# A change to a kernel

A Trainium2 kernel in raw Bass. Each change is traced through the code before it is run; then its result is given, and at the end why.

## The inputs

From the reference program:

~~~python
kernel_name = 'mk_adj_resnorm_d1_adj_r2_9d6381'
_drawn_inputs = setup_inputs
def setup_inputs(seed: int=0):
    np.random.seed(seed)
    _w = jnp.asarray
    def _rec_inputs():
        import jax
        import jax.numpy as jnp
        _gk = jax.random.key(seed)
        x = -0.0005207 + 1.001 * jax.random.normal(jax.random.fold_in(_gk, 1), (4096, 128), jnp.float32)
        _w = (1.0 + jnp.arange(4096, dtype=jnp.float32)) ** (-0.5)
        _w = _w / _w.mean()
        _pij = jnp.clip(0.000488281 * _w[:, None] * _w[None, :], 0.0, 1.0)
        _a = jax.random.uniform(jax.random.fold_in(_gk, 2), (4096, 4096)) < _pij
        _a = jnp.logical_or(_a, jnp.eye(4096, dtype=bool))
        _af = _a.astype(jnp.float32)
        _af = _af * jax.random.uniform(jax.random.fold_in(_gk, 3), (4096, 4096), jnp.float32, 0.05, 1)
        adj = _af
        return (x, adj)
    x, adj = _rec_inputs()
    def _L0_gnn_setup():
        import jax, jax.numpy as jnp
        import numpy as np
        N = 4096
        D = 128
        L = 3
        def _cxin_conv(x, a, eps, W, b):
            ax = a @ x
            h = ax + (1.0 + eps[0]) * ax
            for i in range(L):
                h = jax.nn.relu(h @ W[i].T + b[i])
            return h
        key = jax.random.key(seed)
        ks = jax.random.split(key, 8)
        s = 1.0 / np.sqrt(D)
        return {'x1': jax.random.normal(ks[0], (N, D), jnp.float32), 'x2': jax.random.normal(ks[1], (N, D), jnp.float32), 'G1': jax.random.uniform(ks[2], (N, N), jnp.float32), 'G2': jax.random.uniform(ks[3], (N, N), jnp.float32), 'eps1': jnp.zeros((1,), jnp.float32), 'eps2': jnp.zeros((1,), jnp.float32), 'W1': jax.random.normal(ks[4], (L, D, D), jnp.float32) * s, 'b1': jnp.zeros((L, D), jnp.float32), 'W2': jax.random.normal(ks[5], (L, D, D), jnp.float32) * s, 'b2': jnp.zeros((L, D), jnp.float32), 'Wm': jax.random.normal(ks[6], (D, 2 * D), jnp.float32) * (1.0 / np.sqrt(2 * D)), 'bm': jnp.zeros((D,), jnp.float32)}
    _L0_gnn_all = _L0_gnn_setup()
    _L0_gnn_in = {k: v for k, v in _L0_gnn_all.items() if k in ('x2', 'eps1', 'eps2', 'W1', 'b1', 'W2', 'b2', 'Wm', 'bm')}
    del _L0_gnn_all
    return {'x': x, 'adj': adj, 'L0_gnn_x2': _L0_gnn_in['x2'], 'L0_gnn_eps1': _L0_gnn_in['eps1'], 'L0_gnn_eps2': _L0_gnn_in['eps2'], 'L0_gnn_W1': _L0_gnn_in['W1'], 'L0_gnn_b1': _L0_gnn_in['b1'], 'L0_gnn_W2': _L0_gnn_in['W2'], 'L0_gnn_b2': _L0_gnn_in['b2'], 'L0_gnn_Wm': _L0_gnn_in['Wm'], 'L0_gnn_bm': _L0_gnn_in['bm']}
def setup_inputs(seed=0):
    import zlib
    import numpy as np
    out = dict(_drawn_inputs(seed))
    spreads = {'L0_gnn_b1': (0.0, 0.1), 'L0_gnn_b2': (0.0, 0.1), 'L0_gnn_bm': (0.0, 0.1)}
    factors = {}
    for name, (base, spread) in spreads.items():
        noise = np.random.default_rng([zlib.crc32(name.encode()), seed]).standard_normal(out[name].shape)
        drawn = base * np.exp(spread * noise) if base else spread * noise
        out[name] = jnp.asarray(drawn.astype(out[name].dtype))
    for name, factor in factors.items():
        out[name] = (out[name] * factor).astype(out[name].dtype)
    return out
~~~

## The kernel

This version passes the check below.

~~~python
from contextlib import ExitStack
import concourse.bass as bass
from concourse import mybir
ALU = mybir.AluOpType
ACT = mybir.ActivationFunctionType
F32 = mybir.dt.float32
F32R = mybir.dt.float32r
P = 128
N = 4096
D = 128
LAYERS = 3
T = N // P
COLS = 512
HALF = COLS // 2
CHUNKS = N // COLS
LAST = CHUNKS - 1
TILES = COLS // P
GSLOTS = 2
GROUPS = T // GSLOTS
GCOLS = GSLOTS * COLS
RING = 8
LOADS = 4
XSLOTS = 4
XPIECES = T // XSLOTS
XCOLS = XSLOTS * D
XPG = XSLOTS // GSLOTS
EPS = 1e-5
NW = 2 * LAYERS + 2
STAGES = LAYERS + 1
LAGS = [3] * GROUPS
FIRST_LAGS = [0] * 13 + [1, 2, 3]
LAST_LAGS = [3] * 12 + [4, 5, 6, 6]
BY_SLOT = 3
NORM_STEP = 13
EARLY = (4, 2, 0)
WARM = 9
FILL = (3, 0, 2)
TAIL = ([(0, 0, None), (0, 1, None), (0, 2, None), (1, 0, 0), (1, 0, 1), (0, 3, None)]
        + [(1, n, half) for n in range(1, STAGES) for half in range(2)])
def columns(half):
    return slice(0, COLS) if half is None else slice(half * HALF, (half + 1) * HALF)
def tiles_of(half):
    cols = columns(half)
    return slice(cols.start // P, cols.stop // P)
def count(m, per_chunk, n, half):
    return m * per_chunk + (n + 1 if half is None else 2 * n + half + 1)
def build(nc, x1, x2, adj, wts, bias, eps, bm, out):
    with ExitStack() as ctx:
        def sb(name, shape, dt=F32):
            return ctx.enter_context(nc.sbuf_tensor(name, shape, dt))
        def pb(name):
            return ctx.enter_context(nc.psum_tensor(name, [P, COLS], F32))
        def sem(name):
            return ctx.enter_context(nc.semaphore(name))
        x1_sb = sb("x1_sb", [P, T * D])
        x2_in = sb("x2_in", [P, 2, XCOLS])
        x_hi = sb("x_hi", [P, 2, T * D], F32R)
        x_lo = sb("x_lo", [P, 2, T * D], F32R)
        a_in = sb("a_in", [P, LOADS, GCOLS])
        a_hi = sb("a_hi", [P, RING, GCOLS], F32R)
        a_lo = sb("a_lo", [P, RING, GCOLS], F32R)
        w_in = sb("w_in", [P, NW, D])
        w_hi = sb("w_hi", [P, NW, D], F32R)
        w_lo = sb("w_lo", [P, NW, D], F32R)
        bias_sb = sb("bias_sb", [P, 2 * LAYERS])
        eps_sb = sb("eps_sb", [P, 2])
        gain = sb("gain", [P, 2])
        bm_sb = sb("bm_sb", [P, 1])
        ident = sb("ident", [P, P])
        ln_eps = sb("ln_eps", [P, 1])
        zeros = sb("zeros", [P, COLS], F32R)
        h = sb("h", [P, 2, COLS])
        h_hi = sb("h_hi", [P, 2, COLS], F32R)
        h_lo = sb("h_lo", [P, 2, COLS], F32R)
        merged_sb = sb("merged_sb", [P, COLS])
        y = sb("y", [P, COLS])
        stats = sb("stats", [P, TILES, 6])
        mv = sb("mv", [P, TILES, 2])
        std = sb("std", [P, TILES])
        rstd = sb("rstd", [P, TILES])
        normed = sb("normed", [P, COLS])
        acc = [pb(f"acc{b}") for b in range(2)]
        mlp = [pb(f"mlp{b}") for b in range(2)]
        merged = pb("merged")
        turned = pb("turned")
        spare = pb("spare")
        mlp2_half = [mlp[1], spare]
        merged_half = [merged, mlp[0]]
        turned_half = [turned, acc[0]]
        a_loaded = [sem(f"a_loaded{s}") for s in range(LOADS)]
        first_loaded = [sem(f"first_loaded{g}") for g in range(BY_SLOT)]
        x_loaded = [[sem(f"x{b + 1}_loaded{s}") for s in range(2)] for b in range(2)]
        w_loaded = sem("w_loaded")
        small_loaded = sem("small_loaded")
        first_hi_ready = sem("first_hi_ready")
        first_lo_ready = sem("first_lo_ready")
        a_hi_ready = sem("a_hi_ready")
        a_lo_ready = sem("a_lo_ready")
        x_hi_ready = sem("x_hi_ready")
        x_lo_ready = sem("x_lo_ready")
        w_hi_ready = sem("w_hi_ready")
        w_lo_ready = sem("w_lo_ready")
        zeros_ready = sem("zeros_ready")
        gain_ready = sem("gain_ready")
        ln_eps_ready = sem("ln_eps_ready")
        ident_zero = sem("ident_zero")
        ident_ready = sem("ident_ready")
        acc1_done = sem("acc1_done")
        group_used = sem("group_used")
        layer_done = [sem(f"layer_done{b}") for b in range(2)]
        h_ready = [sem(f"h_ready{b}") for b in range(2)]
        h_hi_ready = [sem(f"h_hi_ready{b}") for b in range(2)]
        h_lo_ready = [sem(f"h_lo_ready{b}") for b in range(2)]
        merge_done = sem("merge_done")
        merged_ready = sem("merged_ready")
        turn_done = sem("turn_done")
        y_ready = sem("y_ready")
        stats_ready = sem("stats_ready")
        var_ready = sem("var_ready")
        std_ready = sem("std_ready")
        rstd_ready = sem("rstd_ready")
        norm_ready = sem("norm_ready")
        stored = sem("stored")
        normed_free = sem("normed_free")
        last_stored = sem("last_stored")
        adj_rows = adj.rearrange("c g p n -> (c g p) n")
        x_pieces = [x.rearrange("(p j t) d -> j p (t d)", p=P, j=XPIECES) for x in (x1, x2)]
        out_chunks = out.rearrange("(p c t) d -> p c (t d)", p=P, c=CHUNKS)
        block = ctx.enter_context(nc.Block())
        @block.sync
        def _(sp):
            def load_group(c, g):
                if isinstance(c, int) and c == 0:
                    if g >= LOADS:
                        sp.wait_ge(a_lo_ready, g - LOADS + 1)
                else:
                    sp.wait_ge(a_lo_ready, c * GROUPS + (g - LOADS + 1))
                sp.dma_start(a_in[:, g % LOADS, :],
                             adj_rows[bass.ds((c * GROUPS + g) * P, P), :]).then_inc(a_loaded[g % LOADS], 16)
            def load_x(j, b):
                if j >= 2:
                    sp.wait_ge(x_lo_ready, 2 * (j - 2) + b + 1)
                dst = x1_sb[:, j * XCOLS:(j + 1) * XCOLS] if b == 0 else x2_in[:, j % 2, :]
                sp.dma_start(dst, x_pieces[b][j]).then_inc(x_loaded[b][j % 2], 16)
            load_x(0, 0)
            for g in range(GROUPS):
                if g < BY_SLOT:
                    for u, loaded in ((0, first_loaded[g]), (1, a_loaded[g])):
                        cols = slice(u * COLS, (u + 1) * COLS)
                        sp.dma_start(a_in[:, g, cols], adj_rows[g * P:(g + 1) * P, cols]).then_inc(loaded, 16)
                else:
                    load_group(0, g)
                if g == 0:
                    load_x(0, 1)
                if (g + 1) % XPG == 0 and (g + 1) // XPG < XPIECES:
                    load_x((g + 1) // XPG, 0)
                    load_x((g + 1) // XPG, 1)
                if g == 12:
                    sp.dma_start(w_in[:, :, :], wts).then_inc(w_loaded, 16)
            with sp.Fori(1, CHUNKS) as c:
                for g in range(GROUPS):
                    load_group(c, g)
            for half in range(2):
                sp.wait_ge(norm_ready, LAST * TILES + tiles_of(half).stop)
                sp.dma_start(out_chunks[:, LAST, columns(half)], normed[:, columns(half)]).then_inc(last_stored, 16)
            sp.wait_ge(last_stored, 32)
        @block.gpsimd
        def _(pool):
            pool.dma_start(bias_sb[:, :], bias).then_inc(small_loaded, 16)
            pool.dma_start(eps_sb[:, :], eps.to_broadcast([P, 2])).then_inc(small_loaded, 16)
            pool.dma_start(bm_sb[:, :], bm).then_inc(small_loaded, 16)
            nc.gpsimd.memset(ln_eps[:, :], EPS).then_inc(ln_eps_ready, 1)
            nc.gpsimd.memset(ident[:, :], 0.0).then_inc(ident_zero, 1)
            pool.wait_ge(ident_zero, 1)
            nc.gpsimd.affine_select(out=ident[:, :], in_=ident[:, :], compare_op=ALU.not_equal, fill=1.0,
                                    base=0, pattern=[[-1, P]], channel_multiplier=1).then_inc(ident_ready, 1)
            pool.sem_inc(normed_free, 1)
            with pool.Fori(0, LAST) as m:
                pool.wait_ge(norm_ready, (m + 1) * TILES)
                pool.dma_start(out_chunks[:, bass.ds(m, 1), :], normed[:, :]).then_inc(stored, 16)
                pool.wait_ge(stored, (m + 1) * 16)
                pool.sem_inc(normed_free, 1)
        @block.tensor
        def _(pe):
            def accumulate(b, c, g):
                first = isinstance(c, int) and c == 0
                if first:
                    if b == 0 and g >= BY_SLOT:
                        pe.wait_ge(a_lo_ready, g + 1)
                    if g % XPG == 0:
                        pe.wait_ge(x_lo_ready, 2 * (g // XPG) + b + 1)
                else:
                    if b == 0 and g % 2 == 0:
                        pe.wait_ge(a_lo_ready, c * GROUPS + g + 2)
                    if g == 0:
                        pe.wait_ge(h_ready[b], (c - 1) * STAGES + 1)
                s = g % RING
                for u in range(GSLOTS):
                    t = g * GSLOTS + u
                    if first and b == 0 and g < BY_SLOT:
                        pe.wait_ge(a_lo_ready if u else first_lo_ready, g + 1)
                    xh = x_hi[:, b, t * D:(t + 1) * D]
                    xl = x_lo[:, b, t * D:(t + 1) * D]
                    ah = a_hi[:, s, u * COLS:(u + 1) * COLS]
                    al = a_lo[:, s, u * COLS:(u + 1) * COLS]
                    nc.tensor.matmul(acc[b][:, :], xh, ah, start=(t == 0), stop=False)
                    nc.tensor.matmul(acc[b][:, :], xh, al, start=False, stop=False)
                    last = nc.tensor.matmul(acc[b][:, :], xl, ah, start=False, stop=(t == T - 1))
                return last
            def weigh(bank, k, b, start, stop, half=None):
                cols = columns(half)
                hh, hl, o = h_hi[:, b, cols], h_lo[:, b, cols], bank[:, cols]
                nc.tensor.matmul(o, w_hi[:, k, :], hh, start=start, stop=False)
                nc.tensor.matmul(o, w_hi[:, k, :], hl, start=False, stop=False)
                return nc.tensor.matmul(o, w_lo[:, k, :], hh, start=False, stop=stop)
            def layer(b, m, l, half=None):
                pe.wait_ge(h_lo_ready[b], count(m, STAGES, l, half))
                bank = mlp[b] if half is None else mlp2_half[half]
                weigh(bank, b * LAYERS + l, b, True, True, half).then_inc(layer_done[b], 1)
            def merge(b, m, half=None):
                pe.wait_ge(h_lo_ready[b], count(m, STAGES, LAYERS, half if b else None))
                bank = merged if half is None else merged_half[half]
                last = weigh(bank, 2 * LAYERS + b, b, b == 0, b == 1, half)
                if b == 1:
                    last.then_inc(merge_done, 1)
            def turn(m, half=None):
                pe.wait_ge(merged_ready, count(m, 1, 0, half))
                bank = turned if half is None else turned_half[half]
                cols = columns(half)
                for j in range(cols.start, cols.stop, P):
                    last = nc.tensor.transpose(bank[:, j:j + P], merged_sb[:, j:j + P], ident[:, :])
                last.then_inc(turn_done, 1)
            def mlp_step(m, s):
                if 2 <= s < 2 + 2 * LAYERS:
                    layer((s - 2) % 2, m, (s - 2) // 2)
                if s == 9:
                    merge(0, m)
                    merge(1, m)
                if s == 11:
                    turn(m)
            def chunk(c, m, lags, after=lambda left: None):
                behind = 0
                for s in range(GROUPS):
                    last = accumulate(0, c, s)
                    if s == GROUPS - 1:
                        last.then_inc(acc1_done, 1)
                    while behind <= s - lags[s]:
                        accumulate(1, c, behind).then_inc(group_used, 1)
                        behind += 1
                    if m is not None:
                        mlp_step(m, s)
                for g in range(behind, GROUPS):
                    accumulate(1, c, g).then_inc(group_used, 1)
                    after(GROUPS - 1 - g)
            def early_layers(left):
                if left in EARLY:
                    layer(0, LAST, EARLY.index(left))
            def keep_warm(bank, times):
                for _ in range(times):
                    nc.tensor.matmul(bank[:, :], zeros[:, 0:P], zeros[:, :], start=True, stop=True)
            pe.wait_ge(zeros_ready, 1)
            keep_warm(spare, WARM)
            chunk(0, None, FIRST_LAGS)
            pe.wait_ge(w_lo_ready, 1)
            pe.wait_ge(ident_ready, 1)
            with pe.Fori(1, LAST) as c:
                chunk(c, c - 1, LAGS)
            chunk(LAST, LAST - 1, LAST_LAGS, early_layers)
            for l in range(LAYERS):
                if l == LAYERS - 1:
                    merge(0, LAST, 0)
                    merge(0, LAST, 1)
                for half in range(2):
                    layer(1, LAST, l, half)
                keep_warm(acc[1], FILL[l])
            for half in range(2):
                merge(1, LAST, half)
            for half in range(2):
                turn(LAST, half)
        @block.scalar
        def _(act):
            def x_high(j, b):
                act.wait_ge(x_loaded[b][j % 2], 16 * (j // 2 + 1))
                src = x1_sb[:, j * XCOLS:(j + 1) * XCOLS] if b == 0 else x2_in[:, j % 2, :]
                nc.scalar.copy(x_hi[:, b, j * XCOLS:(j + 1) * XCOLS], src).then_inc(x_hi_ready, 1)
            def a_high(c, g):
                s = g % RING
                if isinstance(c, int) and c == 0 and g < BY_SLOT:
                    for u, loaded, ready in ((0, first_loaded[g], first_hi_ready), (1, a_loaded[g], a_hi_ready)):
                        cols = slice(u * COLS, (u + 1) * COLS)
                        act.wait_ge(loaded, 16)
                        nc.scalar.copy(a_hi[:, s, cols], a_in[:, g, cols]).then_inc(ready, 1)
                    return
                act.wait_ge(a_loaded[g % LOADS], c * (16 * GROUPS // LOADS) + 16 * (g // LOADS + 1))
                if not (isinstance(c, int) and c == 0) or g >= RING:
                    act.wait_ge(group_used, c * GROUPS + (g - RING + 1))
                nc.scalar.copy(a_hi[:, s, :], a_in[:, g % LOADS, :]).then_inc(a_hi_ready, 1)
            def take_acc(b, m, half=None):
                if b == 0:
                    act.wait_ge(acc1_done, m + 1)
                else:
                    act.wait_ge(group_used, (m + 1) * GROUPS)
                cols = columns(half)
                nc.scalar.activation(h[:, b, cols], acc[b][:, cols], ACT.Copy,
                                     scale=gain[:, b:b + 1]).then_inc(h_ready[b], 1)
            def take_layer(b, m, l, half=None):
                act.wait_ge(layer_done[b], count(m, LAYERS, l, half))
                k = b * LAYERS + l
                cols = columns(half)
                bank = mlp[b] if half is None else mlp2_half[half]
                nc.scalar.activation(h[:, b, cols], bank[:, cols], ACT.Relu,
                                     bias=bias_sb[:, k:k + 1]).then_inc(h_ready[b], 1)
            def take_merged(m, half=None):
                act.wait_ge(merge_done, count(m, 1, 0, half))
                cols = columns(half)
                bank = merged if half is None else merged_half[half]
                nc.scalar.activation(merged_sb[:, cols], bank[:, cols], ACT.Identity,
                                     bias=bm_sb[:, 0:1]).then_inc(merged_ready, 1)
            def deviation(m, half=None):
                tiles = tiles_of(half)
                act.wait_ge(var_ready, m * TILES + tiles.stop)
                nc.scalar.activation(std[:, tiles], mv[:, tiles, 1], ACT.Sqrt,
                                     bias=ln_eps[:, 0:1]).then_inc(std_ready, 1)
            def mlp_step(m, g):
                if g == 1:
                    take_acc(0, m)
                if g == 3:
                    take_acc(1, m)
                if 4 <= g < 4 + 2 * LAYERS:
                    take_layer((g - 4) % 2, m, (g - 4) // 2)
                if g == 11:
                    take_merged(m)
                if g == NORM_STEP + 2:
                    deviation(m)
            for g in range(GROUPS):
                if g % XPG == 0:
                    x_high(g // XPG, 0)
                a_high(0, g)
                if g % XPG == 0:
                    x_high(g // XPG, 1)
                if g == 14:
                    act.wait_ge(w_loaded, 16)
                    nc.scalar.copy(w_hi[:, :, :], w_in[:, :, :]).then_inc(w_hi_ready, 1)
            act.wait_ge(ln_eps_ready, 1)
            act.wait_ge(gain_ready, 1)
            with act.Fori(1, LAST) as c:
                for g in range(GROUPS):
                    a_high(c, g)
                    mlp_step(c - 1, g)
            for g in range(GROUPS):
                a_high(LAST, g)
                if g < NORM_STEP:
                    mlp_step(LAST - 1, g)
            for b, n, half in TAIL:
                if (b, n) == (0, 2):
                    deviation(LAST - 1)
                if n == 0:
                    take_acc(b, LAST, half)
                else:
                    take_layer(b, LAST, n - 1, half)
            for half in range(2):
                take_merged(LAST, half)
            for half in range(2):
                deviation(LAST, half)
        @block.vector
        def _(dve):
            def x_low(j, b):
                dve.wait_ge(x_hi_ready, 2 * j + b + 1)
                cols = slice(j * XCOLS, (j + 1) * XCOLS)
                src = x1_sb[:, cols] if b == 0 else x2_in[:, j % 2, :]
                nc.vector.tensor_tensor(x_lo[:, b, cols], src, x_hi[:, b, cols].bitcast(F32),
                                        ALU.subtract).then_inc(x_lo_ready, 1)
            def a_low(c, g):
                s = g % RING
                if isinstance(c, int) and c == 0 and g < BY_SLOT:
                    for u, hi, ready in ((0, first_hi_ready, first_lo_ready), (1, a_hi_ready, a_lo_ready)):
                        cols = slice(u * COLS, (u + 1) * COLS)
                        dve.wait_ge(hi, g + 1)
                        nc.vector.tensor_tensor(a_lo[:, s, cols], a_in[:, g, cols], a_hi[:, s, cols].bitcast(F32),
                                                ALU.subtract).then_inc(ready, 1)
                    return
                dve.wait_ge(a_hi_ready, c * GROUPS + g + 1)
                nc.vector.tensor_tensor(a_lo[:, s, :], a_in[:, g % LOADS, :], a_hi[:, s, :].bitcast(F32),
                                        ALU.subtract).then_inc(a_lo_ready, 1)
            def split_h(b, m, n, half=None):
                cols = columns(half)
                done = count(m, STAGES, n, half)
                dve.wait_ge(h_ready[b], done)
                nc.vector.tensor_copy(h_hi[:, b, cols], h[:, b, cols]).then_inc(h_hi_ready[b], 1)
                dve.wait_ge(h_hi_ready[b], done)
                nc.vector.tensor_tensor(h_lo[:, b, cols], h[:, b, cols], h_hi[:, b, cols].bitcast(F32),
                                        ALU.subtract).then_inc(h_lo_ready[b], 1)
            def statistics(m, half=None):
                cols, tiles = columns(half), tiles_of(half)
                dve.wait_ge(turn_done, count(m, 1, 0, half))
                bank = turned if half is None else turned_half[half]
                x = x1_sb[:, bass.ds(m * COLS + cols.start, cols.stop - cols.start)]
                nc.vector.tensor_tensor(y[:, cols], bank[:, cols], x, ALU.add).then_inc(y_ready, 1)
                dve.wait_ge(y_ready, count(m, 1, 0, half))
                for j in range(tiles.start, tiles.stop):
                    nc.vector.bn_stats(stats[:, j, :], y[:, j * D:(j + 1) * D]).then_inc(stats_ready, 1)
                dve.wait_ge(stats_ready, m * TILES + tiles.stop)
            def variances(m, half=None):
                tiles = tiles_of(half)
                for j in range(tiles.start, tiles.stop):
                    nc.vector.bn_aggr(mv[:, j, :], stats[:, j, :]).then_inc(var_ready, 1)
            def normalise(m, half=None):
                tiles = tiles_of(half)
                dve.wait_ge(std_ready, count(m, 1, 0, half))
                nc.vector.reciprocal(rstd[:, tiles], std[:, tiles]).then_inc(rstd_ready, 1)
                dve.wait_ge(rstd_ready, count(m, 1, 0, half))
                if half != 1:
                    dve.wait_ge(normed_free, m + 1)
                for j in range(tiles.start, tiles.stop):
                    nc.vector.tensor_scalar(normed[:, j * D:(j + 1) * D], y[:, j * D:(j + 1) * D],
                                            mv[:, j, 0:1], rstd[:, j:j + 1], ALU.subtract,
                                            ALU.mult).then_inc(norm_ready, 1)
            def mlp_step(m, g):
                if g == 1:
                    split_h(0, m, 0)
                if g == 3:
                    split_h(1, m, 0)
                if 4 <= g < 4 + 2 * LAYERS:
                    split_h((g - 4) % 2, m, (g - 4) // 2 + 1)
                if g == NORM_STEP:
                    statistics(m)
                if g == NORM_STEP + 1:
                    variances(m)
                if g == NORM_STEP + 2:
                    normalise(m)
            nc.vector.memset(zeros[:, :].bitcast(F32), 0.0).then_inc(zeros_ready, 1)
            for g in range(GROUPS):
                if g % XPG == 0:
                    x_low(g // XPG, 0)
                a_low(0, g)
                if g % XPG == 0:
                    x_low(g // XPG, 1)
                if g == 6:
                    dve.wait_ge(small_loaded, 48)
                    nc.vector.tensor_scalar(gain[:, :], eps_sb[:, :], 1.0, 1.0, ALU.add,
                                            ALU.add).then_inc(gain_ready, 1)
                if g == 15:
                    dve.wait_ge(w_hi_ready, 1)
                    nc.vector.tensor_tensor(w_lo[:, :, :], w_in[:, :, :], w_hi[:, :, :].bitcast(F32),
                                            ALU.subtract).then_inc(w_lo_ready, 1)
            with dve.Fori(1, LAST) as c:
                for g in range(GROUPS):
                    a_low(c, g)
                    mlp_step(c - 1, g)
            for g in range(GROUPS):
                a_low(LAST, g)
                if g < NORM_STEP:
                    mlp_step(LAST - 1, g)
            for b, n, half in TAIL:
                if (b, n) == (0, 1):
                    statistics(LAST - 1)
                    variances(LAST - 1)
                if (b, n) == (0, 2):
                    normalise(LAST - 1)
                split_h(b, LAST, n, half)
            for half in range(2):
                statistics(LAST, half)
                variances(LAST, half)
            for half in range(2):
                normalise(LAST, half)
def kernel(x, adj, L0_gnn_x2, L0_gnn_eps1, L0_gnn_eps2, L0_gnn_W1, L0_gnn_b1, L0_gnn_W2, L0_gnn_b2,
           L0_gnn_Wm, L0_gnn_bm):
    import numpy as np
    import concourse.bacc as bacc
    from concourse.bass_utils import run_bass_kernel_spmd
    f = np.ascontiguousarray
    a = np.asarray(adj).reshape(P, CHUNKS, TILES, P, GROUPS, GSLOTS)
    a = f(a.transpose(1, 4, 3, 5, 2, 0)).reshape(CHUNKS, GROUPS, P, GCOLS)
    w1, w2, wm = np.asarray(L0_gnn_W1), np.asarray(L0_gnn_W2), np.asarray(L0_gnn_Wm)
    w = f(np.concatenate([w1, w2, wm.reshape(D, 2, D).transpose(1, 0, 2)]).transpose(2, 0, 1))
    b = f(np.concatenate([np.asarray(L0_gnn_b1), np.asarray(L0_gnn_b2)]).T)
    e = np.concatenate([np.asarray(L0_gnn_eps1), np.asarray(L0_gnn_eps2)]).reshape(1, 2)
    arrays = {"x1": f(x), "x2": f(L0_gnn_x2), "adj_t": a, "wts": w, "bias": b, "eps": f(e),
              "bm": f(L0_gnn_bm).reshape(D, 1)}
    nc = bacc.Bacc("TRN2", target_bir_lowering=False, num_devices=1)
    ins = [nc.dram_tensor(k, v.shape, mybir.dt.from_np(v.dtype), kind="ExternalInput").ap()
           for k, v in arrays.items()]
    out = nc.dram_tensor("out", (N, D), F32, kind="ExternalOutput").ap()
    build(nc, *ins, out)
    r = run_bass_kernel_spmd(nc, [arrays], core_ids=[0])
    return r.results[0]["out"]
~~~

## The check

Each version is built for the chip and then run in the instruction-level simulator with its race detector on. The run must end, and the outputs must be finite and agree with the reference within bounds. A version can fail by a data race, a semaphore race, a deadlock, NaN or inf, wrong values, a read of memory that it has not written, or a refusal by the build. The simulator fills memory that was never written with NaN and refuses most reads of bytes that still belong to an earlier tile. The race detector takes semaphore waits and drains, with what follows from them, as order. Queue order serves between TensorE's matmuls and transposes, except in the row-tile case below; on another engine it does not order a compute instruction's write after an earlier compute instruction's read, whatever the distance. It also counts as data races, when nothing orders them, two engines on one PSUM bank and 32-partition quadrant, reads included; two matmuls from different row tiles of one tiling mode into one bank and quadrant; and two Pool instructions in which different Q7 cores both read or both write the same 16 partitions, the cores being counted from each operand's start partition. A wait on an engine's compute instruction covers its earlier compute instructions. Most reads of SBUF or PSUM bytes last written under another tensor's name are refused, padding included.

## Change 1, to the kernel above

~~~diff
--- before.py
+++ after.py
@@ -34,7 +34,7 @@
 NORM_STEP = 13
 EARLY = (4, 2, 0)
 WARM = 9
-FILL = (3, 0, 2)
+FILL = (2, 0, 2)
 TAIL = ([(0, 0, None), (0, 1, None), (0, 2, None), (1, 0, 0), (1, 0, 1), (0, 3, None)]
         + [(1, n, half) for n in range(1, STAGES) for half in range(2)])
 def columns(half):
@@ -44,7 +44,7 @@
     return slice(cols.start // P, cols.stop // P)
 def count(m, per_chunk, n, half):
     return m * per_chunk + (n + 1 if half is None else 2 * n + half + 1)
-def build(nc, x1, x2, adj, wts, bias, eps, bm, out):
+def build(nc, x1, x2, adj, wts, bias, bias2_row, eps, bm, out):
     with ExitStack() as ctx:
         def sb(name, shape, dt=F32):
             return ctx.enter_context(nc.sbuf_tensor(name, shape, dt))
@@ -63,6 +63,10 @@
         w_hi = sb("w_hi", [P, NW, D], F32R)
         w_lo = sb("w_lo", [P, NW, D], F32R)
         bias_sb = sb("bias_sb", [P, 2 * LAYERS])
+        row_in = sb("row_in", [1, LAYERS * D])
+        row_hi = sb("row_hi", [1, LAYERS * D], F32R)
+        row_lo = sb("row_lo", [1, LAYERS * D], F32R)
+        ones = sb("ones", [1, HALF], F32R)
         eps_sb = sb("eps_sb", [P, 2])
         gain = sb("gain", [P, 2])
         bm_sb = sb("bm_sb", [P, 1])
@@ -78,13 +82,16 @@
         mv = sb("mv", [P, TILES, 2])
         std = sb("std", [P, TILES])
         rstd = sb("rstd", [P, TILES])
+        var_rstd = sb("var_rstd", [P, TILES])
+        half_square = sb("half_square", [P, TILES])
+        scale = sb("scale", [P, TILES])
         normed = sb("normed", [P, COLS])
         acc = [pb(f"acc{b}") for b in range(2)]
         mlp = [pb(f"mlp{b}") for b in range(2)]
         merged = pb("merged")
         turned = pb("turned")
         spare = pb("spare")
-        mlp2_half = [mlp[1], spare]
+        mlp2_half = [[mlp[1], spare], [acc[1], acc[0]], [mlp[1], spare]]
         merged_half = [merged, mlp[0]]
         turned_half = [turned, acc[0]]
         a_loaded = [sem(f"a_loaded{s}") for s in range(LOADS)]
@@ -100,7 +107,10 @@
         x_lo_ready = sem("x_lo_ready")
         w_hi_ready = sem("w_hi_ready")
         w_lo_ready = sem("w_lo_ready")
+        row_hi_ready = sem("row_hi_ready")
+        row_lo_ready = sem("row_lo_ready")
         zeros_ready = sem("zeros_ready")
+        ones_ready = sem("ones_ready")
         gain_ready = sem("gain_ready")
         ln_eps_ready = sem("ln_eps_ready")
         ident_zero = sem("ident_zero")
@@ -111,6 +121,7 @@
         h_ready = [sem(f"h_ready{b}") for b in range(2)]
         h_hi_ready = [sem(f"h_hi_ready{b}") for b in range(2)]
         h_lo_ready = [sem(f"h_lo_ready{b}") for b in range(2)]
+        half_hi_ready = sem("half_hi_ready")
         merge_done = sem("merge_done")
         merged_ready = sem("merged_ready")
         turn_done = sem("turn_done")
@@ -119,6 +130,7 @@
         var_ready = sem("var_ready")
         std_ready = sem("std_ready")
         rstd_ready = sem("rstd_ready")
+        refined = sem("refined")
         norm_ready = sem("norm_ready")
         stored = sem("stored")
         normed_free = sem("normed_free")
@@ -169,6 +181,7 @@
             pool.dma_start(bias_sb[:, :], bias).then_inc(small_loaded, 16)
             pool.dma_start(eps_sb[:, :], eps.to_broadcast([P, 2])).then_inc(small_loaded, 16)
             pool.dma_start(bm_sb[:, :], bm).then_inc(small_loaded, 16)
+            pool.dma_start(row_in[:, :], bias2_row).then_inc(small_loaded, 16)
             nc.gpsimd.memset(ln_eps[:, :], EPS).then_inc(ln_eps_ready, 1)
             nc.gpsimd.memset(ident[:, :], 0.0).then_inc(ident_zero, 1)
             pool.wait_ge(ident_zero, 1)
@@ -215,8 +228,13 @@
                 return nc.tensor.matmul(o, w_lo[:, k, :], hh, start=False, stop=stop)
             def layer(b, m, l, half=None):
                 pe.wait_ge(h_lo_ready[b], count(m, STAGES, l, half))
-                bank = mlp[b] if half is None else mlp2_half[half]
-                weigh(bank, b * LAYERS + l, b, True, True, half).then_inc(layer_done[b], 1)
+                bank = mlp[b] if half is None else mlp2_half[l][half]
+                weigh(bank, b * LAYERS + l, b, half is None, True, half).then_inc(layer_done[b], 1)
+            def bias_first(l, half):
+                bank = mlp2_half[l][half]
+                for n, row in enumerate((row_hi, row_lo)):
+                    nc.tensor.matmul(bank[:, columns(half)], row[:, l * D:(l + 1) * D], ones[:, :],
+                                     start=(n == 0), stop=False)
             def merge(b, m, half=None):
                 pe.wait_ge(h_lo_ready[b], count(m, STAGES, LAYERS, half if b else None))
                 bank = merged if half is None else merged_half[half]
@@ -263,16 +281,28 @@
             chunk(0, None, FIRST_LAGS)
             pe.wait_ge(w_lo_ready, 1)
             pe.wait_ge(ident_ready, 1)
+            pe.wait_ge(row_lo_ready, 1)
+            pe.wait_ge(ones_ready, 1)
             with pe.Fori(1, LAST) as c:
                 chunk(c, c - 1, LAGS)
             chunk(LAST, LAST - 1, LAST_LAGS, early_layers)
-            for l in range(LAYERS):
-                if l == LAYERS - 1:
-                    merge(0, LAST, 0)
-                    merge(0, LAST, 1)
-                for half in range(2):
-                    layer(1, LAST, l, half)
-                keep_warm(acc[1], FILL[l])
+            bias_first(0, 0)
+            bias_first(0, 1)
+            layer(1, LAST, 0, 0)
+            layer(1, LAST, 0, 1)
+            bias_first(1, 0)
+            bias_first(1, 1)
+            keep_warm(turned, FILL[0])
+            layer(1, LAST, 1, 0)
+            bias_first(2, 0)
+            layer(1, LAST, 1, 1)
+            bias_first(2, 1)
+            merge(0, LAST, 0)
+            merge(0, LAST, 1)
+            keep_warm(turned, FILL[1])
+            layer(1, LAST, 2, 0)
+            layer(1, LAST, 2, 1)
+            keep_warm(turned, FILL[2])
             for half in range(2):
                 merge(1, LAST, half)
             for half in range(2):
@@ -301,15 +331,19 @@
                 else:
                     act.wait_ge(group_used, (m + 1) * GROUPS)
                 cols = columns(half)
-                nc.scalar.activation(h[:, b, cols], acc[b][:, cols], ACT.Copy,
-                                     scale=gain[:, b:b + 1]).then_inc(h_ready[b], 1)
+                dst, ready = (h, h_ready[b]) if half is None else (h_hi, half_hi_ready)
+                nc.scalar.activation(dst[:, b, cols], acc[b][:, cols], ACT.Copy,
+                                     scale=gain[:, b:b + 1]).then_inc(ready, 1)
             def take_layer(b, m, l, half=None):
                 act.wait_ge(layer_done[b], count(m, LAYERS, l, half))
-                k = b * LAYERS + l
-                cols = columns(half)
-                bank = mlp[b] if half is None else mlp2_half[half]
-                nc.scalar.activation(h[:, b, cols], bank[:, cols], ACT.Relu,
-                                     bias=bias_sb[:, k:k + 1]).then_inc(h_ready[b], 1)
+                if half is None:
+                    k = b * LAYERS + l
+                    nc.scalar.activation(h[:, b, :], mlp[b][:, :], ACT.Relu,
+                                         bias=bias_sb[:, k:k + 1]).then_inc(h_ready[b], 1)
+                else:
+                    cols = columns(half)
+                    nc.scalar.activation(h_hi[:, b, cols], mlp2_half[l][half][:, cols],
+                                         ACT.Relu).then_inc(half_hi_ready, 1)
             def take_merged(m, half=None):
                 act.wait_ge(merge_done, count(m, 1, 0, half))
                 cols = columns(half)
@@ -341,8 +375,9 @@
                 if g == 14:
                     act.wait_ge(w_loaded, 16)
                     nc.scalar.copy(w_hi[:, :, :], w_in[:, :, :]).then_inc(w_hi_ready, 1)
+                    act.wait_ge(gain_ready, 1)
+                    nc.scalar.copy(row_hi[:, :], row_in[:, :]).then_inc(row_hi_ready, 1)
             act.wait_ge(ln_eps_ready, 1)
-            act.wait_ge(gain_ready, 1)
             with act.Fori(1, LAST) as c:
                 for g in range(GROUPS):
                     a_high(c, g)
@@ -382,14 +417,23 @@
                 dve.wait_ge(a_hi_ready, c * GROUPS + g + 1)
                 nc.vector.tensor_tensor(a_lo[:, s, :], a_in[:, g % LOADS, :], a_hi[:, s, :].bitcast(F32),
                                         ALU.subtract).then_inc(a_lo_ready, 1)
-            def split_h(b, m, n, half=None):
+            def split_h(b, m, n):
+                done = count(m, STAGES, n, None)
+                dve.wait_ge(h_ready[b], done)
+                nc.vector.tensor_copy(h_hi[:, b, :], h[:, b, :]).then_inc(h_hi_ready[b], 1)
+                dve.wait_ge(h_hi_ready[b], done)
+                nc.vector.tensor_tensor(h_lo[:, b, :], h[:, b, :], h_hi[:, b, :].bitcast(F32),
+                                        ALU.subtract).then_inc(h_lo_ready[b], 1)
+            def low_half(n, half):
                 cols = columns(half)
-                done = count(m, STAGES, n, half)
-                dve.wait_ge(h_ready[b], done)
-                nc.vector.tensor_copy(h_hi[:, b, cols], h[:, b, cols]).then_inc(h_hi_ready[b], 1)
-                dve.wait_ge(h_hi_ready[b], done)
-                nc.vector.tensor_tensor(h_lo[:, b, cols], h[:, b, cols], h_hi[:, b, cols].bitcast(F32),
-                                        ALU.subtract).then_inc(h_lo_ready[b], 1)
+                dve.wait_ge(half_hi_ready, 2 * n + half + 1)
+                if n == 0:
+                    bank, scalar, op = acc[1], gain[:, 1:2], ALU.mult
+                else:
+                    bank, scalar, op = mlp2_half[n - 1][half], 0.0, ALU.max
+                nc.vector.scalar_tensor_tensor(out=h_lo[:, 1, cols], in0=bank[:, cols], scalar=scalar,
+                                               in1=h_hi[:, 1, cols].bitcast(F32), op0=op,
+                                               op1=ALU.subtract).then_inc(h_lo_ready[1], 1)
             def statistics(m, half=None):
                 cols, tiles = columns(half), tiles_of(half)
                 dve.wait_ge(turn_done, count(m, 1, 0, half))
@@ -409,11 +453,21 @@
                 dve.wait_ge(std_ready, count(m, 1, 0, half))
                 nc.vector.reciprocal(rstd[:, tiles], std[:, tiles]).then_inc(rstd_ready, 1)
                 dve.wait_ge(rstd_ready, count(m, 1, 0, half))
+                r = rstd[:, tiles]
+                nc.vector.scalar_tensor_tensor(out=var_rstd[:, tiles], in0=mv[:, tiles, 1], scalar=EPS, in1=r,
+                                               op0=ALU.add, op1=ALU.mult).then_inc(refined, 1)
+                dve.wait_ge(refined, (m + (half or 0)) * 3 + 1)
+                nc.vector.scalar_tensor_tensor(out=half_square[:, tiles], in0=var_rstd[:, tiles], scalar=-0.5,
+                                               in1=r, op0=ALU.mult, op1=ALU.mult).then_inc(refined, 1)
+                dve.wait_ge(refined, (m + (half or 0)) * 3 + 2)
+                nc.vector.scalar_tensor_tensor(out=scale[:, tiles], in0=half_square[:, tiles], scalar=1.5,
+                                               in1=r, op0=ALU.add, op1=ALU.mult).then_inc(refined, 1)
+                dve.wait_ge(refined, (m + (half or 0)) * 3 + 3)
                 if half != 1:
                     dve.wait_ge(normed_free, m + 1)
                 for j in range(tiles.start, tiles.stop):
                     nc.vector.tensor_scalar(normed[:, j * D:(j + 1) * D], y[:, j * D:(j + 1) * D],
-                                            mv[:, j, 0:1], rstd[:, j:j + 1], ALU.subtract,
+                                            mv[:, j, 0:1], scale[:, j:j + 1], ALU.subtract,
                                             ALU.mult).then_inc(norm_ready, 1)
             def mlp_step(m, g):
                 if g == 1:
@@ -429,6 +483,7 @@
                 if g == NORM_STEP + 2:
                     normalise(m)
             nc.vector.memset(zeros[:, :].bitcast(F32), 0.0).then_inc(zeros_ready, 1)
+            nc.vector.memset(ones[:, :].bitcast(F32), 1.0).then_inc(ones_ready, 1)
             for g in range(GROUPS):
                 if g % XPG == 0:
                     x_low(g // XPG, 0)
@@ -436,13 +491,16 @@
                 if g % XPG == 0:
                     x_low(g // XPG, 1)
                 if g == 6:
-                    dve.wait_ge(small_loaded, 48)
+                    dve.wait_ge(small_loaded, 64)
                     nc.vector.tensor_scalar(gain[:, :], eps_sb[:, :], 1.0, 1.0, ALU.add,
                                             ALU.add).then_inc(gain_ready, 1)
                 if g == 15:
                     dve.wait_ge(w_hi_ready, 1)
                     nc.vector.tensor_tensor(w_lo[:, :, :], w_in[:, :, :], w_hi[:, :, :].bitcast(F32),
                                             ALU.subtract).then_inc(w_lo_ready, 1)
+                    dve.wait_ge(row_hi_ready, 1)
+                    nc.vector.tensor_tensor(row_lo[:, :], row_in[:, :], row_hi[:, :].bitcast(F32),
+                                            ALU.subtract).then_inc(row_lo_ready, 1)
             with dve.Fori(1, LAST) as c:
                 for g in range(GROUPS):
                     a_low(c, g)
@@ -457,7 +515,10 @@
                     variances(LAST - 1)
                 if (b, n) == (0, 2):
                     normalise(LAST - 1)
-                split_h(b, LAST, n, half)
+                if half is None:
+                    split_h(b, LAST, n)
+                else:
+                    low_half(n, half)
             for half in range(2):
                 statistics(LAST, half)
                 variances(LAST, half)
@@ -475,7 +536,8 @@
     w = f(np.concatenate([w1, w2, wm.reshape(D, 2, D).transpose(1, 0, 2)]).transpose(2, 0, 1))
     b = f(np.concatenate([np.asarray(L0_gnn_b1), np.asarray(L0_gnn_b2)]).T)
     e = np.concatenate([np.asarray(L0_gnn_eps1), np.asarray(L0_gnn_eps2)]).reshape(1, 2)
-    arrays = {"x1": f(x), "x2": f(L0_gnn_x2), "adj_t": a, "wts": w, "bias": b, "eps": f(e),
+    arrays = {"x1": f(x), "x2": f(L0_gnn_x2), "adj_t": a, "wts": w, "bias": b,
+              "bias2_row": f(L0_gnn_b2).reshape(1, LAYERS * D), "eps": f(e),
               "bm": f(L0_gnn_bm).reshape(D, 1)}
     nc = bacc.Bacc("TRN2", target_bir_lowering=False, num_devices=1)
     ins = [nc.dram_tensor(k, v.shape, mybir.dt.from_np(v.dtype), kind="ExternalInput").ap()
~~~

### Trace

1. The hunks, in order.
- `FILL[0]` goes from 3 to 2.
- `build` gains `bias2_row`.
- New one-partition tensors `row_in`, `row_hi`, `row_lo` [1, 384] and `ones` [1, 256].
- New `var_rstd`, `half_square`, `scale`; `mlp2_half` becomes per layer: [mlp[1], spare], [acc[1], acc[0]], [mlp[1], spare].
- New semaphores `row_hi_ready`, `row_lo_ready`, `ones_ready`, `half_hi_ready`, `refined`.
- Pool: a fourth DMA on `small_loaded`.
- PE: half layers run with start False after `bias_first`; two new waits; the tail is reordered; `keep_warm` moves to `turned`.
- ACT: half steps write `h_hi` and increment `half_hi_ready`; copy of `row_hi`; the `gain_ready` wait moves up.
- DVE: `low_half` reads PSUM; a Newton step in `normalise`; memset of `ones`; `small_loaded` 64; `row_lo`.
- Host: `bias2_row`.

2. Bias row. Four DMAs of 16 give 64, which matches `dve.wait_ge(small_loaded, 64)`. ACT reads `row_in` after `act.wait_ge(gain_ready, 1)`, which follows that wait. DVE's g == 6 step needs only ACT work before g == 14, so no cycle forms. `row_lo` waits on `row_hi_ready`; PE waits on `row_lo_ready` and `ones_ready`. SBUF growth is 3 × 1536 + 1024 bytes plus three 16-byte rows.

3. SBUF total per partition in KiB: x1_sb 16, x2_in 4, x_hi and x_lo 64, a_in 16, a_hi and a_lo 64, weights 12, ident 0.5, zeros 2, h tensors 12, merged_sb, y, normed 6: 196.5, plus 5.5 new and under 1 of small tensors, about 203 against about 208 usable. In bytes: 201216 + 5632 + about 260 = 207108 against about 212,800. It fits.

4. Counts, LAST = 7. `h_lo_ready[1]` stands at 28 after chunks 0..6. `count(7, 4, l, half)` = 28 + 2l + half + 1: 29, 30 for l = 0, up to 35, 36 for the merge. `low_half(n, half)` gives these in TAIL order. `half_hi_ready` runs 1..8, matching `2 * n + half + 1`. `refined`: m = 0 waits 1, 2, 3; m = 6 waits 19..21; m = 7 half 0 waits 22..24; half 1 waits 25..27. All agree. `h_ready[1]` is last awaited by PE at 6·4+1 = 25, reached in chunk 6.

5. Bank acc[1], stage n = 0. TAIL holds (1, 0, 0) then (1, 0, 1). ACT runs `take_acc(1, 7, 0)`: wait `group_used` 128, read `acc[1][:, 0:256]`, increment `half_hi_ready` to 1. Its next instruction is `take_acc(1, 7, 1)`: the same wait on `group_used` 128, already met, then a read of `acc[1][:, 256:512]`. DVE's `low_half(0, 0)` waits for `half_hi_ready` 1 and then reads `in0=bank[:, cols]` with `bank = acc[1]`, columns 0:256. Does anything order that DVE read against ACT's second read? ACT waits for nothing from DVE between its two halves. DVE waits only for value 1, which the first half gives; value 2 is awaited only in `low_half(0, 1)`. Both reads cover 128 partitions of the single bank acc[1]. The Trainium skill, PSUM — Partial Sum Buffer, states that a ScalarE read and a VectorE read on one bank and quadrant collide, even on disjoint columns. In the passing code DVE read `h` in SBUF here, so this pair is new. The two reads are unordered on every schedule.

6. Earlier in the tail: `bias_first(0, 0)` writes mlp[1] right after `chunk(LAST, ...)`, with no wait. The last reader of mlp[1] is `take_layer(1, 6, 2)`, covered by `merge(1, 6)` waiting on `h_lo_ready[1]` 28. `spare` was last written by the first `keep_warm` on PE. Both are ordered.

7. Write of `h_hi[:, 1, 0:256]` by ACT: earlier PE readers are the matmuls of `merge(1, 6)`, covered by `group_used` 128, incremented by a later matmul. Later stages wait on `layer_done[1]` for the same half, and the previous `low_half` read of those columns precedes that layer through `h_lo_ready[1]`. Ordered.

8. Remaining bank reuse. `bias_first(1, 0)` writes acc[1] after `layer(1, 7, 0, 1)` waited for 30, so both DVE and ACT reads are done. `bias_first(1, 1)` writes acc[0], whose read `take_acc(0, 7)` is covered by the early layer's wait on `h_lo_ready[0]`. `bias_first(2, 0)` follows the wait for 31, which is `low_half(1, 0)` reading mlp[1]; `bias_first(2, 1)` follows 32 for `spare`. For n ≥ 1 the two halves sit in different banks, so the collision of step 5 does not repeat. `keep_warm(turned, 2)` follows the wait for 29, which comes after `statistics(6)` in DVE order, and a wait covers earlier instructions of that engine. `turn(7, 1)` into acc[0] follows the wait for 36, after `low_half(2, 1)`.

9. Row tiles. `bias_first` has K = 1 at partition 0 into the bank that K = 128 matmuls then extend. All start at row 0, so no two different row tiles of one mode meet. Flags: start on the first bias matmul clears the bank's bits and overwrites; the rest add onto the same columns. M = 128 covers all four quadrants.

10. Operands. `low_half` takes one PSUM tensor input, `h_hi` from SBUF and an SBUF pointer scalar, all from partition 0; legal. ACT already writes F32R tensors by copy. Whether a one-row float32r matmul is accepted, the Trainium skill does not say; this stays an open risk at build.

11. Values. b2 shaped (3, 128) flattens so that `row[:, l*D:(l+1)*D]` is layer l's bias, placed on output partitions. `max(x, 0) − h_hi` is the low part of the Relu. The Newton step gives r·(1.5 − 0.5·v·r²), correct. `var_rstd` is rewritten for a new chunk after the wait on `rstd_ready`, which covers earlier DVE reads.

12. Weighing. A build refusal of the one-row matmul is possible but not shown by any printed line. The unordered ACT and DVE reads of acc[1] in step 5 are certain and are the first fault the run would meet. The forecast is a data race on bank acc[1] between `take_acc(1, LAST, 1)` and `low_half(0, 0)`.

Verdict before the run: it fails with a data race (chance of passing: 5 in 100).

### Result

The version failed with a data race.

~~~text
PsumBankConflict: PSUM bank conflict (core 0): DVE READ(acc1) and the earlier Activation READ(acc1) both use PSUM bank 1, partitions 0-31, and nothing orders them: the earlier instruction is Activation instruction #224 and engine DVE is only synchronized with Activation instructions through #223.
Prior Instruction I-1449 : ACT Activation wait:S[group_used]>=128 out=[dt.float32r@h_hi_set+768:[[1024, 128], [1, 256]]] in=[dt.float32@acc1_set+256:[[512, 128], [1, 256]], 0, dt.float32@gain_set+1:[[2, 128], [1, 1]], 0] func=ActivationFunctionType.Copy  update:S[half_hi_ready]++1
Current Instruction I-1812 : DVE TensorScalarPtr wait:S[half_hi_ready]>=1 out=[dt.float32r@h_lo_set+512:[[1024, 128], [1, 256]]] in=[dt.float32@acc1_set:[[512, 128], [1, 256]], dt.float32@gain_set+1:[[2, 128], [1, 1]], dt.float32@h_hi_set+512:[[1024, 128], [1, 256]]] op0=AluOpType.mult reverse0=False op1=AluOpType.subtract reverse1=False apply_transpose=False is_tensor_scalar_addr=False is_scalar_tensor_tensor=True is_tensor_tensor_scan=False negate_second_output=False  update:S[h_lo_ready1]++1
~~~

## Trying a fix

Step 5 found this: `I-1812` is `low_half(0, 0)`, released by `half_hi_ready` 1 from Activation instruction #223; the unordered #224, `I-1449`, is `take_acc(1, LAST, 1)` reading `acc1_set+256`. Stage 0 alone shares one bank, so both its DVE reads must await 2.

~~~diff
--- before.py
+++ after.py
@@ -427,5 +427,5 @@
             def low_half(n, half):
                 cols = columns(half)
-                dve.wait_ge(half_hi_ready, 2 * n + half + 1)
+                dve.wait_ge(half_hi_ready, max(2, 2 * n + half + 1))
                 if n == 0:
                     bank, scalar, op = acc[1], gain[:, 1:2], ALU.mult
~~~

The waits become 2, 2, 3, 4 up to 8, so every DVE read of acc[1] in stage 0 follows both ACT reads. ACT needs nothing from DVE between those halves, so no cycle forms. Later stages keep separate banks per half, and PE's wait for 30 covers bank reuse. No tensor or semaphore is added. The remaining risk is a later fault in the reordered tail or the numerical bounds, neither of which the stopped run reached. Chance of passing: 90 in 100.

The patched version passed the check.

The run confirms that awaiting 2 before both stage 0 reads orders them after ScalarE's reads, and that the reordered tail and the bounds pass the check; the patched version was not run on a chip. It cures the fault by removing the colliding overlap, and gives up only the early start of `low_half(0, 0)`. The change stays otherwise whole, and later stages keep their waits. The code shows no other place to mend.

## Why change 1 failed

The rule that decides the case comes from the Trainium skill, PSUM — Partial Sum Buffer: two engines on one bank and quadrant at once collide, reads against reads and disjoint columns included.

Before the change, `split_h` took its input from `h` in SBUF, so between these two engines only ScalarE read the bank.

By the same page a chip would be harmed when the reads overlap: a collision error, and colliding readers mostly get wrong data (not run on a chip).

The trace in hindsight. Step 5 decided it.

Step 10 left the build open. The failing run already got past the build, and the patched version keeps `bias_first` unchanged and passes, so both the build and the checker accept it; that settles nothing about the chip.

Step 10's "an SBUF pointer scalar" holds only for n = 0. For n ≥ 1 `low_half` passes the immediate 0.0, which does not change the step's conclusion. The trace named no second fault, and the run of the patched version showed none.

To carry over. When a change lets a second engine use a PSUM bank, check that each of its accesses is ordered, one way or the other, against every access by the first engine to the same bank and 32-partition quadrant, reads against reads included and whichever columns they touch.
